# A change to a kernel

A Trainium2 kernel in raw Bass. Each change is traced through the code before it is run; then its result is given, and at the end why.

## The inputs

From the reference program:

~~~python
kernel_name = 'mk_lm_tower_d1_tok_ids768_r4_c7bfab'
~~~

The reference program's inputs, by name, type and shape:

~~~text
x: int32 [32, 128]
mask_BS_i1_0: int32 [32, 128]
pos_BS: int32 [32, 128]
L0_tok_word_emb: float32 [30522, 192]
L0_tok_pos_emb: float32 [128, 192]
L0_tok_type_emb: float32 [2, 192]
L0_tok_gamma: float32 [192]
L0_tok_beta: float32 [192]
L0_attn_Wk: float32 [192, 192]
L0_attn_Wq: float32 [192, 192]
L0_attn_Wv: float32 [192, 192]
L0_ffn_router_w: float32 [8, 192]
L0_ffn_w1: float32 [8, 512, 192]
L0_ffn_w2: float32 [8, 192, 512]
~~~

## The kernel

This version passes the check below. Parts that the changes do not touch are left out, as marked.

~~~python
import concourse.bass as bass
from concourse import mybir
from contextlib import ExitStack
def tower_kernel(nc, ids, pt_rows, word_emb, pos_emb, type_emb, gamma, beta,
                 wq, wk, wv_t, router_t, w1_t, w2_t, out):
    fp32, fp16, bf16, i32, u32 = (mybir.dt.float32, mybir.dt.float16, mybir.dt.bfloat16,
                                  mybir.dt.int32, mybir.dt.uint32)
    ALU = mybir.AluOpType
    ACT = mybir.ActivationFunctionType
    AX = mybir.AxisListType.X
    P = 128
    D = word_emb.shape[1]
    D2 = D - P
    TILES = ids.shape[1]
    TOKENS = TILES * P
    E = router_t.shape[1]
    I = w1_t.shape[1] // E
    IC = I // P
    TOP = 2
    CH = 4
    CHUNKS = TILES // CH
    PAIRS = TILES // 2
    XC = 2 * D
    ROW = XC + 4
    REGION = TOKENS + P
    SLOTS = (TOP * TOKENS + E * (P - 1)) // P
    SLOTS = SLOTS + (-SLOTS) % 4
    REST = E * P
    PADS = 2 * E
    TRASH = PADS * TOP * P
    LEAD = 2
    ctx = ExitStack()
    with ctx:
        def sb(name, shape, dt=fp32):
            return ctx.enter_context(nc.sbuf_tensor(name, shape, dt))
        def sem(name):
            return ctx.enter_context(nc.semaphore(name))
        sorted_rows = nc.dram_tensor("sorted_rows", (E * REGION + REST, ROW), fp16, kind="Internal").ap()
        y_rows = nc.dram_tensor("y_rows", (TOP * TOKENS + TRASH, D), fp32, kind="Internal").ap()
        stage = sb("stage", [P, E, 2, I])
        carved = [0]
        def carve(shape, dt=fp32):
            n = 1
            for x in shape:
                n *= x
            words = n if dt == fp32 else n // 2
            at, carved[0] = carved[0], carved[0] + words
            ap = stage[:].rearrange("p e a i -> p (e a i)")[:, at:at + words]
            ap = ap if dt == fp32 else ap.bitcast(dt)
            names = " ".join("abc"[:len(shape)])
            return ap.rearrange(f"p ({names}) -> p {names}", **dict(zip("abc", shape))) if len(shape) > 1 else ap
        ident = sb("ident", [P, P])
        ident16 = sb("ident16", [P, P], fp16)
        before = sb("before", [P, P], bf16)
        ones_b = sb("ones_b", [P, P], bf16)
        mean_w = sb("mean_w", [P, P])
        ones_f = sb("ones_f", [P, P])
        part = sb("part", [P, 2])
        part_i = sb("part_i", [P, 2], i32)
        iota_e = sb("iota_e", [P, E])
# ... lines 61 to 74 left out
        mv_w = sb("mv_w", [P, CH, 2])
        st_h = sb("st_h", [P, CH, 6])
        mv_h = sb("mv_h", [P, CH, 2])
        eps = sb("eps", [P, 2])
        root_ln = sb("root_ln", [P, 4, CH])
# ... lines 80 to 118 left out
        place = sb("place", [P, CH, E])
        place_k = sb("place_k", [P, TOP, CH, E])
        slot_f = sb("slot_f", [P, TOP, CH])
        slot = [sb(f"slot{n}", [P, TOP, CH], i32) for n in range(2)]
        w1 = sb("w1", [P, E, 4, I], fp16)
        w2 = sb("w2", [P, E, IC, 2, D], fp16)
        sq = sb("sq", [P, 3, 16])
        sqs = sb("sqs", [P, 7])
        scale_i = sb("scale_i", [P, 4, 2], i32)
        scale = sb("scale", [P, 8])
        cnt = sb("cnt", [P, E])
        cnt_i = sb("cnt_i", [P, E], i32)
        tiles_e = sb("tiles_e", [P, E])
        jump = sb("jump", [P, E])
        last_e = sb("last_e", [P, E])
        e_f = sb("e_f", [P, SLOTS])
        row_f = sb("row_f", [P, SLOTS])
        e_i = sb("e_i", [P, SLOTS], i32)
        row_i = sb("row_i", [P, SLOTS], i32)
        base_i = sb("base_i", [P, E], i32)
        xin = [carve((ROW,), fp16) for n in range(4)]
        xT = [carve((3, P), fp16) for n in range(2)]
        hs = [carve((I,)) for n in range(2)]
        hT = [carve((2, IC, P), fp16) for n in range(2)]
        y_lo = [carve((D,)) for n in range(2)]
        y_sb = [carve((D,)) for n in range(4)]
        y_to = [sb(f"y_to{n}", [P, 1], i32) for n in range(4)]
        imp = sb("imp", [P, E])
        bal = sb("bal", [P, TOP, TILES, E])
        wgt = sb("wgt", [P, TOP, TILES])
        wsum = sb("wsum", [P, TILES])
        junk = [bal[:].rearrange("p k t e -> p (k t e)").bitcast(bf16)[:, n * I:(n + 1) * I] for n in range(2)]
        word_f = word[:].rearrange("p t d -> p (t d)")
        n_pads = PADS * ROW // 2
        pads = word_f[:, 0:n_pads].rearrange("p (n r) -> p n r", n=PADS)
        passed = word_f[:, n_pads:n_pads + SLOTS * E].rearrange("p (t e) -> p t e", e=E)
        back = [word[:, 8 * n:8 * n + 8, :].rearrange("p (b k) d -> p b k d", k=2) for n in range(4)]
        STEPS = range(-8, PAIRS + 6)
        def chunk(k):
            return 0 <= k < CHUNKS
        def pair(j):
            return 0 <= j < PAIRS
        SUM_AT = {0: 1, 10: 2}
        AT_RANKS, AT_BATCH = CH * E, (2 * CH + 1) * E
        bank = [ctx.enter_context(nc.psum_tensor(f"bank{n}", [P, 512], fp32)) for n in range(8)]
        s_ids, s_small, s_attw, s_gb = sem("ids_in"), sem("small_in"), sem("attn_w_in"), sem("gb_in")
        s_w1in, s_w2in, s_rin = sem("w1_in"), sem("w2_in"), sem("router_in")
        s_word = [sem(f"words_in{n}") for n in range(2)]
        s_pt = [sem(f"pt_ids_in{n}") for n in range(2)]
        s_const = sem("const_ready")
        s_vc, s_ac, s_gc = sem("vector_step"), sem("squares_done"), sem("gpsimd_step")
        s_ac2 = sem("scalar_step")
        s_alone = sem("waits_alone")
        s_tab = sem("tables_ready")
        s_wqk, s_wqk_sb = sem("wqk_done"), sem("wqk_ready")
        s_oh, s_emb, s_embadd = sem("onehot_ready"), sem("emb_done"), sem("emb_added")
        s_wv, s_hv, s_coef = sem("word_variances_ready"), sem("h_variances_ready"), sem("coefs_ready")
        s_wg, s_hg, s_bg = sem("word_guesses_ready"), sem("h_guesses_ready"), sem("batch_guesses_ready")
        s_rowvar, s_bv = sem("rowvar_ready"), sem("batch_var_done")
        s_r2v, s_r2 = sem("second_variances_ready"), sem("second_guesses_ready")
        s_r2c, s_x2 = sem("second_coefs_ready"), sem("x2_ready")
        s_eps = sem("eps_ready")
        s_xn, s_xt, s_xtsb = sem("xn_ready"), sem("xnT_done"), sem("xnT_ready")
        s_g, s_gsb, s_v, s_vsb = sem("g_done"), sem("g_ready"), sem("v_done"), sem("v_ready")
        s_s, s_max, s_p = sem("scores_done"), sem("max_ready"), sem("p_ready")
        s_pt_, s_ptsb, s_o, s_res = sem("pT_done"), sem("pT_ready"), sem("o_done"), sem("residual_added")
        s_rows, s_x2t, s_x2tsb, s_lg = sem("rows_ready"), sem("x2T_done"), sem("x2T_ready"), sem("logits_done")
        s_lgx, s_ex, s_mk, s_rk = sem("logits_shifted"), sem("exp_ready"), sem("marks_ready"), sem("ranks_done")
        s_slot = sem("slots_ready")
        s_scat = [sem(f"scattered{n}") for n in range(4)]
        s_sq, s_sqs, s_scale = sem("squares_ready"), sem("squares_summed"), sem("scale_ready")
        s_whi, s_wlo = sem("w_high_ready"), sem("w_low_ready")
        s_plan, s_pads, s_pad = sem("plan_ready"), sem("padding_ready"), sem("padding_written")
        s_xin = [sem(f"x_in{n}") for n in range(4)]
        s_xft, s_xftsb, s_h1, s_hs = sem("xT_done"), sem("xT_ready"), sem("h_done"), sem("silu_ready")
        s_ht, s_hi, s_lo = sem("hT_done"), sem("hT_high_ready"), sem("hT_low_ready")
        s_y, s_ylo, s_ysb, s_to = sem("y_done"), sem("y_low_ready"), sem("y_ready"), sem("y_place_ready")
        s_ysc = [sem(f"y_scattered{n}") for n in range(4)]
        s_imp, s_wgt = sem("importance_done"), sem("weights_ready")
        s_back = [sem(f"y_back{n}") for n in range(4)]
        s_fin = sem("result_ready")
        s_out = [sem(f"result_out{n}") for n in range(4)]
        class Steps:
            def __init__(self, eng, s):
                self.eng, self.s, self.n = eng, s, 0
            def did(self, ins):
                self.n += 1
                ins.then_inc(self.s, 1)
                return self.n
            def wait(self, link=None):
                self.eng.wait_ge(self.s, self.n if link is None else link)
        def alone(eng):
            eng.sem_inc(s_alone, 1)
        def need(eng, s, n):
            if n > 0:
                eng.wait_ge(s, n)
        def mm(out_, lhsT, rhs, start, stop):
            return nc.tensor.matmul(out_, lhsT, rhs, start=start, stop=stop)
        def run_experts(eng, step):
            for t in range(4):
                step(t, t, 0)
            with eng.Fori(1, SLOTS // 4) as i:
                for q in range(4):
                    step(i * 4 + q, q, i * 4)
            for t in range(SLOTS, SLOTS + 3):
                step(t, t % 4, t - t % 4)
        block = ctx.enter_context(nc.Block())
        @block.sync
        def _(sp):
# ... lines 228 to 232 left out
            def chunk_ids(k):
                need(sp, s_oh, k - 1)
                sp.dma_start(pt_ids[k % 2][:], pt_rows[:, k, :, :].partition_broadcast(P)).then_inc(s_pt[k % 2], 16)
            chunk_ids(0)
# ... lines 237 to 282 left out
        def _(pool):
# ... lines 284 to 287 left out
            def words(c):
                need(pool, s_word[c % 2], 16 * CH * (c // 2))
                for t in range(c * CH, (c + 1) * CH):
                    gp.indirect_dma_start(word[:, t, :], None, word_emb,
                                          bass.IndirectOffsetOnAxis(ids_sb[:, t:t + 1], 0))\
                      .then_inc(s_word[c % 2], 16)
# ... lines 294 to 344 left out
        def _(pe):
# ... lines 346 to 348 left out
            def multiply_wq_wk():
                pe.wait_ge(s_attw, 6 * 16)
                for m, (lo, n) in enumerate(((0, P), (P, D2))):
                    mm(g[0:n, m * D:(m + 1) * D], wq_sb[:, 0, lo:lo + n], wk_sb[:, 0, :], True, False)
                    last = mm(g[0:n, m * D:(m + 1) * D], wq_sb[0:D2, 1, lo:lo + n], wk_sb[0:D2, 1, :], False, True)
                last.then_inc(s_wqk, 1)
            def embed(k, q):
                if q == 0:
                    pe.wait_ge(s_oh, k + 1)
                need(pe, s_embadd, 2 * k + q)
                for u in range(2):
                    dst = emb[:, u * D:(u + 1) * D]
                    t = slice((2 * q + u) * P, (2 * q + u + 1) * P)
                    for n in range(3):
                        mm(dst, onehot[:, 0, t], tab_p[n][:, 0, :], n == 0, False)
                    last = mm(dst, onehot[:, 1, t], type_p[:], False, True)
                last.then_inc(s_emb, 1)
            def batch_mean(k):
                pe.wait_ge(s_rowvar, k + 1)
                need(pe, s_lgx, k - 5 + 1)
                mm(small[:, AT_BATCH:AT_BATCH + CH], mean_w[:], rowvar[:], True, True).then_inc(s_bv, 1)
            def transpose_xn(j):
                par = j % 2
                pe.wait_ge(s_xn, j + 1)
                need(pe, s_xtsb, j)
                for u in range(2):
                    nc.tensor.transpose(xt[:, u * P:(u + 1) * P], xn[par][:, u, 0:P], ident[:])
                    last = nc.tensor.transpose(xt[0:D2, (2 + u) * P:(3 + u) * P], xn[par][:, u, P:D], ident[:])
                last.then_inc(s_xt, 1)
            def project(j):
                par = j % 2
                if j == 0:
                    pe.wait_ge(s_wqk_sb, 1)
                pe.wait_ge(s_xtsb, j + 1)
                need(pe, s_gsb, j)
                for m, (lo, n) in enumerate(((0, P), (P, D2))):
                    dst = g[0:n, m * 2 * P:(m + 1) * 2 * P]
                    mm(dst, wqk[:, 0, lo:lo + n], xnT[par][:, 0, :], True, False)
                    last = mm(dst, wqk[0:D2, 1, lo:lo + n], xnT[par][0:D2, 1, :], False, True)
                last.then_inc(s_g, 1)
                need(pe, s_vsb, j)
                for u in range(2):
                    dst = v[:, u * D:(u + 1) * D]
                    mm(dst, xnT[par][:, 0, u * P:(u + 1) * P], wv_sb[:, 0, :], True, False)
                    last = mm(dst, xnT[par][0:D2, 1, u * P:(u + 1) * P], wv_sb[0:D2, 1, :], False, True)
                last.then_inc(s_v, 1)
            def scores(j):
                par = j % 2
                pe.wait_ge(s_gsb, j + 1)
                need(pe, s_ptsb, j)
                for u in range(2):
                    dst, c = s[:, u * P:(u + 1) * P], slice(u * P, (u + 1) * P)
                    mm(dst, gT[par][:, 0, c], xnT[par][:, 0, c], True, False)
                    last = mm(dst, gT[par][0:D2, 1, c], xnT[par][0:D2, 1, c], False, True)
                last.then_inc(s_s, 1)
            def transpose_p(j):
                pe.wait_ge(s_p, j + 1)
                for u in range(2):
                    last = nc.tensor.transpose(s[:, (2 + u) * P:(3 + u) * P], pr[j % 2][:, u, :], ident[:])
                last.then_inc(s_pt_, 1)
            def attend(j):
                par = j % 2
                need(pe, s_res, j)
                if j in SUM_AT:
                    n = SUM_AT[j]
                    pe.wait_ge(s_sqs, n + 1)
                    mm(o[:, 2 * D:2 * D + 1], ones_f[:], sqs[:, n:n + 1], True, True)
                pe.wait_ge(s_ptsb, j + 1)
                pe.wait_ge(s_vsb, j + 1)
                for u in range(2):
                    last = mm(o[:, u * D:(u + 1) * D], prT[par][:, u, :], v_sb[par][:, u, :], True, True)
                last.then_inc(s_o, 1)
            x2t = x2t_b[:].bitcast(fp16)
            def transpose_rows(r, q):
                pe.wait_ge(s_rows, r + 1)
                need(pe, s_x2tsb, 2 * r + q)
                for u in range(2):
                    for k in range(3):
                        at = (3 * u + k) * P
                        last = nc.tensor.transpose(x2t[:, at:at + P],
                                                   rows[r % 4][:, 2 * q + u, k * P:(k + 1) * P], ident16[:])
                last.then_inc(s_x2t, 1)
            def logits(r):
                need(pe, s_slot, r)
                need(pe, s_bg, min(r + 5, CHUNKS))
                for t in range(CH):
                    pe.wait_ge(s_x2tsb, 2 * r + t // 2 + 1)
                    for k, (a, b) in enumerate(((0, 0), (1, 0), (0, 1), (2, 2), (2, 3))):
                        last = mm(small[:, t * E:(t + 1) * E], x2T[:, t, a, :], rt[:, b, :], k == 0, k == 4)
                last.then_inc(s_lg, 1)
            def ranks(r):
                pe.wait_ge(s_mk, r + 1)
                need(pe, s_bg, min(r + 6, CHUNKS))
                at = AT_RANKS
                mm(small[:, at:at + (CH + 1) * E], before[:], marks[:].rearrange("p t e -> p (t e)"), True, False)
                for t in range(CH):
                    last = mm(small[:, at + (t + 1) * E:at + (CH + 1) * E], ones_b[:],
                              marks[:, t:t + 1, :].to_broadcast([P, CH - t, E]), False, t == CH - 1)
                last.then_inc(s_rk, 1)
            pe.wait_ge(s_sqs, 1)
            mm(o[:, 2 * D:2 * D + 1], ones_f[:], sqs[:, 0:1], True, True).then_inc(s_sq, 1)
            for j in STEPS:
                c = j // 2
                if j == -3:
                    multiply_wq_wk()
                if pair(j):
                    scores(j)
                if pair(j - 1):
                    attend(j - 1)
                if j % 2 == 0:
                    if chunk(c + 4):
                        embed(c + 4, 0)
                    if pair(j + 1):
                        project(j + 1)
                    if chunk(c - 2):
                        transpose_rows(c - 2, 0)
                    if chunk(c + 2):
                        batch_mean(c + 2)
                    if pair(j):
                        transpose_p(j)
                    if chunk(c - 2):
                        transpose_rows(c - 2, 1)
                    if pair(j + 2):
                        transpose_xn(j + 2)
                    if chunk(c - 3):
                        ranks(c - 3)
                else:
                    if pair(j + 1):
                        project(j + 1)
                    if chunk(c + 4):
                        embed(c + 4, 1)
                    if chunk(c - 2):
                        logits(c - 2)
                    if pair(j):
                        transpose_p(j)
                    if pair(j + 2):
                        transpose_xn(j + 2)
            xt_b = bank[0][:].bitcast(fp16)
            h_b, ht_b, y_b = [bank[1], bank[2]], [bank[3], bank[4]], [bank[5], bank[6]]
            for x in (s_xft,):
                pe.sem_inc(x, 4)
            for x in (s_h1, s_ht, s_y):
                pe.sem_inc(x, LEAD)
            w1_f = w1[:].rearrange("p e a i -> p (e a i)")
            w2_f = w2[:].rearrange("p e c a d -> p (e c a d)")
            def load_experts(at):
                return nc.values_load_multi_w_load_instructions(
                    e_i[0:1, bass.ds(at, 4)], engines=(mybir.EngineType.PE,), min_val=0, max_val=E - 1,
                    skip_runtime_bounds_check_because="the plan keeps it below E")[1]
            def experts(t, q, r):
                fixed = isinstance(t, int)
                if fixed and t == 0:
                    loaded[0] = (None,) * 4 + tuple(load_experts(0))
                if fixed and t == SLOTS:
                    loaded[0] = tuple(load_experts(SLOTS - 4)) + (None,) * 4
                if not fixed and q == 0:
                    loaded[0] = tuple(load_experts(r - 4)) + tuple(load_experts(r))
                if not fixed or 1 <= t <= SLOTS:
                    e = loaded[0][4 + q - 1]
                    pe.wait_ge(s_xftsb, t + LEAD)
                    pe.wait_ge(s_hs, t - 1 + LEAD - 1)
                    for k, (a, b) in enumerate(((0, 0), (1, 0), (0, 1), (2, 2), (2, 3))):
                        last = mm(h_b[(q - 1) % 2][:], xT[(q - 1) % 2][:, a, :],
                                  w1_f[:, bass.ds(e * (4 * I) + b * I, I)], k == 0, k == 4)
                    last.then_inc(s_h1, 1)
                if not fixed or t < SLOTS:
                    pe.wait_ge(s_xin[q], r * 4 + 16)
                    pe.wait_ge(s_xftsb, t + LEAD)
                    for k in range(3):
# ... lines 518 to 544 left out
        def _(dve):
# ... lines 546 to 548 left out
            def refine(n, var, eps_value):
                y, t = root_0[:, n, :], root_t[:, n, :]
                did(ve.scalar_tensor_tensor(out=t, in0=y, scalar=-0.5, in1=y, op0=ALU.mult, op1=ALU.mult)); wait()
                did(ve.scalar_tensor_tensor(out=t, in0=var, scalar=eps_value, in1=t, op0=ALU.add, op1=ALU.mult)); wait()
                return did(ve.scalar_tensor_tensor(out=root[:, n, :], in0=t, scalar=1.5, in1=y,
                                                   op0=ALU.add, op1=ALU.mult))
# ... lines 555 to 564 left out
            did(ve.tensor_scalar(part_i[:, 1:2], part_i[:, 0:1], 31, None, ALU.bitwise_and)); wait()
            did(ve.tensor_copy(part[:], part_i[:])); wait()
            ve.nop().then_inc(s_tab, 1)
            dve.wait_ge(s_gb, 32)
            u0, sh = scale_i, 23
            sc = scale[:].bitcast(i32)
            def exponent(dst, src, mul, add):
                did(ve.tensor_scalar(dst, src, mul, add, ALU.mult, ALU.add)); wait()
                did(ve.tensor_scalar(dst, dst, sh, None, ALU.arith_shift_left)); wait()
            def exponent_of(n):
                u = u0[:, n, 0:1]
                did(ve.tensor_copy(sqs[:, 3 + n:4 + n], bank[4][:, 2 * D:2 * D + 1])); wait()
                did(ve.tensor_scalar(u, sqs[:, 3 + n:4 + n].bitcast(i32), 24, None, ALU.logical_shift_right)); wait()
                return u
            def low(dst, src, hi, by):
                return ve.scalar_tensor_tensor(out=dst, in0=src, scalar=by, in1=hi, op0=ALU.mult, op1=ALU.subtract)
            def sum_squares(n, squares, cols):
                dve.wait_ge(s_ac, squares)
                ve.reduce_sum(sqs[:, n:n + 1], sq[:, n, 0:cols], axis=AX).then_inc(s_sqs, 1)
            def w1_scales():
                u = exponent_of(1)
                exponent(sc[:, 0:1], u, -1.0, 202.0)
                exponent(sc[:, 1:2], u, 1.0, 52.0)
                exponent(sc[:, 4:5], u, -1.0, 198.0)
                exponent(sc[:, 5:6], u, 1.0, 56.0)
                ve.nop().then_inc(s_scale, 1)
            def w2_scales():
                u = exponent_of(2)
                exponent(sc[:, 2:3], u, -1.0, 202.0)
                exponent(sc[:, 3:4], u, 1.0, 52.0)
                did(ve.tensor_tensor(scale[:, 6:7], scale[:, 3:4], scale[:, 5:6], ALU.mult)); wait()
                ve.nop().then_inc(s_scale, 1)
            def keep_wqk():
                dve.wait_ge(s_wqk, 1)
                did(ve.tensor_copy(wqk[:, 0, :], bank[1][:, 0:D]))
                did(ve.tensor_copy(wqk[0:D2, 1, :], bank[1][0:D2, D:2 * D])); wait()
                ve.nop().then_inc(s_wqk_sb, 1)
            w2_s = stage[:].rearrange("p e a i -> p (e a i)")[:, 0:E * IC * D].rearrange("p (e c d) -> p e c d", e=E, c=IC)
            def weights(j, part):
                if j == 0 and part == 0:
                    sum_squares(1, 17, 16)
                if 3 <= j < 7:
                    if part == 0:
                        dve.wait_ge(s_whi, j - 2)
                    n = 4 * (j - 3) + part
                    e, k = n // 2, n % 2
                    done = did(low(w1[:, e, 2 * k + 1, :], stage[:, e, k, :], w1[:, e, 2 * k, :], scale[:, 0:1]))
                    if part == 3:
                        wait(done)
                        ve.nop().then_inc(s_wlo, 1)
                if j == 10 and part == 0:
                    sum_squares(2, 33, 16)
                if 13 <= j < 17 and part % 2 == 0:
                    if part == 0:
                        dve.wait_ge(s_whi, 4 + j - 12)
                    e = 2 * (j - 13) + part // 2
                    done = did(low(w2[:, e, :, 1, :], w2_s[:, e], w2[:, e, :, 0, :], scale[:, 2:3]))
                    if part == 2:
                        wait(done)
                        ve.nop().then_inc(s_wlo, 1)
            sum_squares(0, 1, 1)
            dve.wait_ge(s_sq, 1)
            u = exponent_of(0)
            exponent(sqs[:, 6:7].bitcast(i32), u, -1.0, 202.0)
            exponent(sc[:, 7:8], u, 1.0, 52.0)
            for k in range(2):
                did(ve.tensor_scalar(rt[:, 2 * k, :], rt_f[:, k, :], sqs[:, 6:7], None, ALU.mult))
            wait()
            for k in range(2):
                did(low(rt[:, 2 * k + 1, :], rt_f[:, k, :], rt[:, 2 * k, :], sqs[:, 6:7]))
            wait()
            ve.nop().then_inc(s_wlo, 2)
            def one_hots(k):
                need(dve, s_emb, 2 * k)
                dve.wait_ge(s_pt[k % 2], 16 * (k // 2 + 1))
                did(ve.tensor_scalar(onehot[:, 0, :], pt_ids[k % 2][:, 0, :], part[:, 0:1], None, ALU.is_equal))
                ve.tensor_scalar(onehot[:, 1, :], pt_ids[k % 2][:, 1, :], part[:, 1:2], None, ALU.is_equal)\
                    .then_inc(s_oh, 1)
            def add_words(k, q):
                t = CH * k + 2 * q
                dve.wait_ge(s_word[k % 2], 16 * CH * (k // 2 + 1))
                dve.wait_ge(s_emb, 2 * k + q + 1)
                ve.tensor_tensor(word[:, t:t + 2, :], word[:, t:t + 2, :],
                                 bank[5][:, 0:2 * D].rearrange("p (u d) -> p u d", u=2), ALU.add).then_inc(s_embadd, 1)
                return 2 * k + q + 1
            def word_stats(k, q, added):
                dve.wait_ge(s_embadd, added)
                for u in range(2):
                    last = did(ve.bn_stats(st_w[:, 2 * q + u, :], word[:, CH * k + 2 * q + u, :]))
                return last
            def aggregate(mv, st, done, ready):
                wait(done)
                for t in range(CH):
                    last = did(ve.bn_aggr(mv[:, t, :], st[:, t, :]))
                wait(last)
                ve.nop().then_inc(ready, 1)
            def gamma_part(k):
                dve.wait_ge(s_wg, k + 1)
                refine(0, mv_w[:, :, 1], 1e-12)
                for t in range(CH):
                    last = did(ve.scalar_tensor_tensor(out=word[:, CH * k + t, :], in0=word[:, CH * k + t, :],
                                                       scalar=mv_w[:, t, 0:1], in1=gb[:, 0, :],
                                                       op0=ALU.subtract, op1=ALU.mult))
                return last
            def beta_part(k, done):
                wait(done)
                for t in range(CH):
                    last = did(ve.scalar_tensor_tensor(out=h[:, CH * k + t, :], in0=word[:, CH * k + t, :],
                                                       scalar=root[:, 0, t:t + 1], in1=gb[:, 1, :],
                                                       op0=ALU.mult, op1=ALU.add))
                return last
            def h_stats(k, done):
                wait(done)
                for t in range(CH):
                    last = did(ve.bn_stats(st_h[:, t, :], h[:, CH * k + t, :]))
                return last
            def row_variance(k):
                dve.wait_ge(s_hg, k + 1)
                wait(refine(1, mv_h[:, :, 1], 1e-5))
                did(ve.tensor_tensor(root_t[:, 1, :], root[:, 1, :], root[:, 1, :], ALU.mult)); wait()
                ve.tensor_tensor(rowvar[:], root_t[:, 1, :], mv_h[:, :, 1], ALU.mult).then_inc(s_rowvar, 1)
            def coefs(k):
                tiles = slice(CH * k, CH * (k + 1))
                dve.wait_ge(s_bg, k + 1)
                wait(refine(2, batch_var[:], 1e-5))
                did(ve.tensor_tensor(coef1[:, tiles], root[:, 1, :], root[:, 2, :], ALU.mult)); wait()
                ve.scalar_tensor_tensor(out=shift1[:, tiles], in0=mv_h[:, :, 0], scalar=-1.0, in1=coef1[:, tiles],
                                        op0=ALU.mult, op1=ALU.mult).then_inc(s_coef, 1)
            def row_max(j):
                dve.wait_ge(s_s, j + 1)
                need(dve, s_p, j - 1)
                ve.tensor_reduce(nmax[j % 2][:], bank[3][:, 0:2 * P].rearrange("p (u k) -> p u k", u=2),
                                 axis=AX, op=ALU.max, negate=True).then_inc(s_max, 1)
            def residual(j):
# ... lines 699 to 701 left out
                dve.wait_ge(s_o, j + 1)
                if j in SUM_AT:
                    (w1_scales if SUM_AT[j] == 1 else w2_scales)()
                wait(r)
                for u in range(2):
# ... lines 707 to 711 left out
            def residual_stats(j):
                for u in range(2):
                    last = did(ve.bn_stats(st2[j % 2][:, u, :], h[:, 2 * j + u, :]))
                return last
            def residual_aggr(j, done):
                wait(done)
                for u in range(2):
                    last = did(ve.bn_aggr(mv2[:, 2 * j + u, :], st2[j % 2][:, u, :]))
                if j % 2:
                    wait(last)
                    ve.nop().then_inc(s_r2v, 1)
            def second_coefs(r):
                m = mv2[:, CH * r:CH * (r + 1), :]
                dve.wait_ge(s_r2, r + 1)
                wait(refine(3, m[:, :, 1], 1e-5))
                ve.scalar_tensor_tensor(out=shift2[:], in0=m[:, :, 0], scalar=-1.0, in1=root[:, 3, :],
                                        op0=ALU.mult, op1=ALU.mult).then_inc(s_r2c, 1)
            segs = ((0, P, 0, P), (P, D, 2 * P, 2 * P + D2))
            def row_parts(r):
                row = rows[r % 4]
                dve.wait_ge(s_x2, r + 1)
                need(dve, s_scat[r % 4], 16 * TOP * CH * (r // 4))
                for a, b, lo, hi in segs:
                    last = did(ve.tensor_copy(row[:, :, lo:hi], x2[:, :, a:b]))
                wait(last)
                for a, b, lo, hi in segs:
                    last = did(ve.tensor_tensor(row[:, :, lo + b - a:hi + b - a], x2[:, :, a:b], row[:, :, lo:hi],
                                                ALU.subtract))
                wait(last)
                ve.nop().then_inc(s_rows, 1)
            def shift_logits(r):
                dve.wait_ge(s_lg, r + 1)
                lgp = bank[7][:, 0:CH * E].rearrange("p (t e) -> p t e", t=CH)
                did(ve.tensor_reduce(lmax[:], lgp, axis=AX, op=ALU.max)); wait()
                ve.tensor_tensor(lg[:], lgp, lmax[:].unsqueeze(2).to_broadcast([P, CH, E]), ALU.subtract)\
                    .then_inc(s_lgx, 1)
            def choose(r):
# ... lines 749 to 765 left out
                did(ve.tensor_copy(meta[:, :, D], idxf[:, :, 0]))
                did(ve.tensor_copy(meta[:, :, D + 1], token2[:, tiles]))
                did(ve.tensor_copy(top_p[:, :, tiles].rearrange("p k t -> p t k"), top8[:, :, 0:TOP]))
                wait(last)
                ve.tensor_tensor(marks[:, 0:CH, :], picked[:, 0, tiles, :], picked[:, 1, tiles, :], ALU.add)\
                    .then_inc(s_mk, 1)
            def find_places(r):
                tiles = slice(CH * r, CH * (r + 1))
                dve.wait_ge(s_rk, r + 1)
                rk = bank[7][:, CH * E:(2 * CH + 1) * E].rearrange("p (t e) -> p t e", e=E)
                did(ve.tensor_tensor(place[:], rk[:, 0:CH, :], base[:].unsqueeze(1).to_broadcast([P, CH, E]), ALU.add))
                wait()
                for k in range(TOP):
                    last = did(ve.tensor_tensor(place_k[:, k, :, :], place[:], picked[:, k, tiles, :], ALU.mult))
                did(ve.tensor_tensor(base[:], base[:], rk[:, CH, :], ALU.add))
                wait(last)
                did(ve.reduce_sum(slot_f[:], place_k[:], axis=AX)); wait()
                need(dve, s_scat[(r - 2) % 4], 16 * TOP * CH * ((r - 2) // 4 + 1))
                ve.tensor_copy(slot[r % 2][:], slot_f[:]).then_inc(s_slot, 1)
            one_hots(0)
            for j in STEPS:
                c = j // 2
                if j == -3:
                    keep_wqk()
                if pair(j - 1):
                    residual(j - 1)
                    residual_aggr(j - 1, residual_stats(j - 1))
                weights(j, 0)
                if j % 2 == 0:
                    if chunk(c + 2):
                        row_variance(c + 2)
                    if chunk(c + 3):
                        gamma_end = gamma_part(c + 3)
                    if chunk(c - 3):
                        choose(c - 3)
                    weights(j, 1)
                    if chunk(c + 4):
                        word_stats(c + 4, 0, add_words(c + 4, 0))
                    weights(j, 2)
                    if pair(j + 1):
                        row_max(j + 1)
                else:
                    if chunk(c + 2):
                        coefs(c + 2)
                    if chunk(c - 3):
                        find_places(c - 3)
                    if chunk(c - 1):
                        second_coefs(c - 1)
                    if chunk(c + 3):
                        aggregate(mv_h, st_h, h_stats(c + 3, beta_part(c + 3, gamma_end)), s_hv)
                    weights(j, 1)
                    if chunk(c - 2):
                        shift_logits(c - 2)
                    if chunk(c + 4):
                        aggregate(mv_w, st_w, word_stats(c + 4, 1, add_words(c + 4, 1)), s_wv)
                    if chunk(c + 5):
                        one_hots(c + 5)
                    weights(j, 2)
                    if pair(j + 1):
                        row_max(j + 1)
                    if chunk(c - 1):
                        row_parts(c - 1)
                weights(j, 3)
            wait()
            did(ve.tensor_copy(base_i[:], base[:]))
            did(ve.tensor_scalar(cnt[:], iota_e[:], float(-REGION), float(P - 1), ALU.mult, ALU.add)); wait()
            did(ve.tensor_tensor(cnt_i[:], base[:], cnt[:], ALU.add)); wait()
            did(ve.tensor_scalar(cnt_i[:], cnt_i[:], 7, None, ALU.logical_shift_right)); wait()
            did(ve.tensor_copy(tiles_e[:], cnt_i[:])); wait()
            did(ve.tensor_tensor(upto[:], upto[:], tiles_e[:].unsqueeze(1).to_broadcast([P, E, E]), ALU.mult))
            did(ve.tensor_scalar(jump[:], tiles_e[:], float(-P), float(REGION), ALU.mult, ALU.add)); wait()
            did(ve.reduce_sum(last_e[:], upto[:], axis=AX)); wait()
            did(ve.tensor_tensor(passed, tile_no[:].unsqueeze(2).to_broadcast([P, SLOTS, E]),
                                 last_e[:].unsqueeze(1).to_broadcast([P, SLOTS, E]), ALU.is_ge)); wait()
            did(ve.reduce_sum(e_f[:], passed, axis=AX)); wait()
            did(ve.tensor_scalar(e_f[:], e_f[:], float(E - 1), None, ALU.min))
            did(ve.tensor_tensor(passed, passed, jump[:].unsqueeze(1).to_broadcast([P, SLOTS, E]), ALU.mult)); wait()
            did(ve.tensor_copy(e_i[:], e_f[:]))
            did(ve.reduce_sum(row_f[:], passed, axis=AX)); wait()
            did(ve.scalar_tensor_tensor(out=row_i[:], in0=tile_no[:], scalar=float(P), in1=row_f[:],
                                        op0=ALU.mult, op1=ALU.add)); wait()
            ve.nop().then_inc(s_plan, 1)
            dve.sem_inc(s_lo, LEAD)
            dve.sem_inc(s_ysb, LEAD)
            dve.sem_inc(s_to, 4)
            def experts(t, q, r):
                fixed = isinstance(t, int)
                if not fixed or t >= 3:
                    m = (q - 3) % 4
                    dve.wait_ge(s_y, t - 3 + 1 + LEAD)
                    dve.wait_ge(s_ylo, t - 3 + 1)
                    ve.scalar_tensor_tensor(out=y_sb[m][:], in0=bank[5 + m % 2][:, 0:D], scalar=scale[:, 6:7],
# ... lines 858 to 896 left out
        def _(act):
            ac = nc.scalar
            links = Steps(act, s_ac2)
            def square_room(n):
                if n >= 2:
                    act.wait_ge(s_ac, n - 1)
            def guess(n, var, eps_col, done):
                links.did(ac.activation(root_ln[:, n, :], var, ACT.Ln, bias=eps[:, eps_col:eps_col + 1])); links.wait()
                ac.activation(root_0[:, n, :], root_ln[:, n, :], ACT.Exp, scale=-0.5).then_inc(done, 1)
            def embedding_guess(k):
                act.wait_ge(s_wv, k + 1)
                guess(0, mv_w[:, :, 1], 0, s_wg)
            def first_guess(k):
                act.wait_ge(s_hv, k + 1)
                guess(1, mv_h[:, :, 1], 1, s_hg)
            def batch_guess(k):
                act.wait_ge(s_bv, k + 1)
                links.did(ac.copy(batch_var[:], bank[7][:, AT_BATCH:AT_BATCH + CH])); links.wait()
                guess(2, batch_var[:], 1, s_bg)
            def second_guess(r):
                act.wait_ge(s_r2v, r + 1)
                guess(3, mv2[:, CH * r:CH * (r + 1), 1], 1, s_r2)
            def normalise(j):
                act.wait_ge(s_coef, j // 2 + 1)
                need(act, s_xt, j - 1)
                for u in range(2):
                    t = 2 * j + u
                    last = ac.activation(xn[j % 2][:, u, :], h[:, t, :], ACT.Identity, scale=coef1[:, t:t + 1],
                                         bias=shift1[:, t:t + 1])
                last.then_inc(s_xn, 1)
            def keep_xnT(j):
                act.wait_ge(s_xt, j + 1)
                need(act, s_s, j - 1)
                need(act, s_v, j - 1)
                ac.copy(xnT[j % 2][:, 0, :], bank[0][:, 0:2 * P])
                ac.copy(xnT[j % 2][0:D2, 1, :], bank[0][0:D2, 2 * P:4 * P]).then_inc(s_xtsb, 1)
            def keep_g(j):
                act.wait_ge(s_g, j + 1)
                need(act, s_s, j - 1)
                ac.copy(gT[j % 2][:, 0, :], bank[1][:, 0:2 * P])
                ac.copy(gT[j % 2][0:D2, 1, :], bank[1][0:D2, 2 * P:4 * P]).then_inc(s_gsb, 1)
            def keep_v(j):
                act.wait_ge(s_v, j + 1)
                need(act, s_o, j - 1)
                ac.copy(v_sb[j % 2][:].rearrange("p u d -> p (u d)"), bank[2][:, 0:2 * D]).then_inc(s_vsb, 1)
            def softmax(j):
                par = j % 2
                act.wait_ge(s_max, j + 1)
                need(act, s_pt_, j - 1)
                need(act, s_res, j - 1)
                for u in range(2):
                    last = ac.activation(pr[par][:, u, :], bank[3][:, u * P:(u + 1) * P], ACT.Exp,
                                         bias=nmax[par][:, u:u + 1], accum_out=rsum[par][:, u:u + 1])
                last.then_inc(s_p, 1)
            def keep_pT(j):
                act.wait_ge(s_pt_, j + 1)
                need(act, s_o, j - 1)
                ac.copy(prT[j % 2][:].rearrange("p u k -> p (u k)"), bank[3][:, 2 * P:4 * P]).then_inc(s_ptsb, 1)
            def second_norm(r):
                act.wait_ge(s_r2c, r + 1)
                need(act, s_rows, r)
                for t in range(CH):
                    last = ac.activation(x2[:, t, :], h[:, CH * r + t, :], ACT.Identity, scale=root[:, 3, t:t + 1],
                                         bias=shift2[:, t:t + 1])
                last.then_inc(s_x2, 1)
            def keep_x2T(r, q):
                need(act, s_lg, r)
                act.wait_ge(s_x2t, 2 * r + q + 1)
                ac.copy(x2T[:, 2 * q:2 * q + 2, :, :].rearrange("p u k t -> p (u k t)"),
                        bank[6][:].bitcast(fp16)[:, 0:6 * P]).then_inc(s_x2tsb, 1)
            def exp_logits(r):
                act.wait_ge(s_lgx, r + 1)
                ac.activation(lg[:], lg[:], ACT.Exp, scale=scale[:, 7:8]).then_inc(s_ex, 1)
            w2_s = stage[:].rearrange("p e a i -> p (e a i)")[:, 0:E * IC * D].rearrange("p (e c d) -> p e c d", e=E, c=IC)
            def square_w1(n):
                square_room(1 + n)
                ac.activation(junk[(1 + n) % 2], stage[:, n // 2, n % 2, :], ACT.Square,
                              accum_out=sq[:, 1, n:n + 1]).then_inc(s_ac, 1)
            def square_w2(n):
                square_room(17 + n)
                ac.activation(junk[(17 + n) % 2][:, 0:2 * D].rearrange("p (c d) -> p c d", c=2),
                              w2_s[:, n // 2, 2 * (n % 2):2 * (n % 2) + 2], ACT.Square,
                              accum_out=sq[:, 2, n:n + 1]).then_inc(s_ac, 1)
            def weights(j):
                if -4 <= j < 0:
                    act.wait_ge(s_w1in, 48)
                    for n in range(4 * (j + 4), 4 * (j + 5)):
                        square_w1(n)
                if 2 <= j < 6:
                    act.wait_ge(s_scale, 1)
                    for n in range(4 * (j - 2), 4 * (j - 1)):
                        e, k = n // 2, n % 2
                        last = ac.activation(w1[:, e, 2 * k, :], stage[:, e, k, :], ACT.Copy, scale=scale[:, 0:1])
                    last.then_inc(s_whi, 1)
                if 8 <= j < 10:
                    act.wait_ge(s_w2in, 16)
                    for n in range(8 * (j - 8), 8 * (j - 7)):
                        square_w2(n)
                if 12 <= j < 16:
                    act.wait_ge(s_scale, 2)
                    for e in range(2 * (j - 12), 2 * (j - 11)):
                        last = ac.activation(w2[:, e, :, 0, :], w2_s[:, e], ACT.Copy, scale=scale[:, 2:3])
                    last.then_inc(s_whi, 1)
            nc.scalar.preload_act_table_set("natural_log_exp_and_others")
            act.wait_ge(s_eps, 2)
            act.wait_ge(s_rin, 48)
            ac.activation(junk[0][:, 0:2 * E], rt_f[:].rearrange("p a e -> p (a e)"), ACT.Square,
                          accum_out=sq[:, 0, 0:1]).then_inc(s_ac, 1)
            for j in STEPS:
                c = j // 2
                if pair(j):
                    softmax(j)
                if j % 2 == 0:
                    if chunk(c + 3):
                        embedding_guess(c + 3)
                    if chunk(c + 2):
                        first_guess(c + 2)
                    if chunk(c - 3):
                        exp_logits(c - 3)
                if pair(j + 1):
                    keep_g(j + 1)
                    keep_v(j + 1)
                if pair(j + 2):
                    normalise(j + 2)
                if j % 2 == 0:
                    if chunk(c - 2):
                        keep_x2T(c - 2, 0)
                    if chunk(c + 2):
                        batch_guess(c + 2)
                if pair(j):
                    keep_pT(j)
                if j % 2 == 0 and chunk(c - 2):
                    keep_x2T(c - 2, 1)
                if pair(j + 2):
                    keep_xnT(j + 2)
                if chunk(c - 1):
                    if j % 2 == 0:
                        second_guess(c - 1)
                    else:
                        second_norm(c - 1)
                weights(j)
            for x in (s_xftsb, s_hs):
                act.sem_inc(x, LEAD)
            def experts(t, q, r):
                fixed = isinstance(t, int)
                if not fixed or 1 <= t <= SLOTS:
                    par = (q - 1) % 2
                    act.wait_ge(s_h1, t + LEAD)
                    act.wait_ge(s_ht, t - 1 + LEAD - 1)
                    ac.activation(hs[par][:], bank[1 + par][:], ACT.Silu, scale=scale[:, 1:2]).then_inc(s_hs, 1)
                if not fixed or t < SLOTS:
                    act.wait_ge(s_xft, t + 1 + 4)
                    act.wait_ge(s_h1, t + 1)
                    ac.copy(xT[q % 2][:].rearrange("p k t -> p (k t)"), bank[0][:].bitcast(fp16)[:, 0:3 * P])\
                      .then_inc(s_xftsb, 1)
                if not fixed or t >= 3:
                    par = (q - 3) % 2
                    act.wait_ge(s_y, t - 3 + 1 + LEAD)
                    act.wait_ge(s_ysb, t - 5 + 1 + LEAD)
                    ac.activation(y_lo[par][:], bank[5 + par][:, D:2 * D], ACT.Copy, scale=scale[:, 6:7]).then_inc(s_ylo, 1)
                if not fixed or 1 <= t <= SLOTS:
                    par = (q - 1) % 2
                    act.wait_ge(s_ht, t + LEAD)
                    act.wait_ge(s_y, t)
                    ac.activation(hT[par][:, 0, :, :].rearrange("p c k -> p (c k)"), bank[3 + par][:], ACT.Copy,
                                  scale=scale[:, 4:5]).then_inc(s_hi, 1)
            run_experts(act, experts)
            out_v = out.rearrange("b p d -> p b d")
            for g in range(TILES // 4):
                act.wait_ge(s_fin, g + 1)
                act.dma_start(out_v[:, 4 * g:4 * g + 4, :], h[:, 4 * g:4 * g + 4, :]).then_inc(s_out[g % 4], 16)
            for g in range(4):
                act.wait_ge(s_out[g], 32)
def kernel(x, mask_BS_i1_0, pos_BS, L0_tok_word_emb, L0_tok_pos_emb, L0_tok_type_emb, L0_tok_gamma,
           L0_tok_beta, L0_attn_Wk, L0_attn_Wq, L0_attn_Wv, L0_ffn_router_w, L0_ffn_w1, L0_ffn_w2):
    import numpy as np
    import concourse.bacc as bacc
    from concourse.bass_utils import run_bass_kernel_spmd
    B, S = x.shape
    E, I, D = L0_ffn_w1.shape
# ... lines 1077 to 1095 left out
    args = [nc.dram_tensor(k, v.shape, mybir.dt.from_np(v.dtype), kind="ExternalInput").ap()
            for k, v in arrays.items()]
    out = nc.dram_tensor("out", (B, S, D), mybir.dt.float32, kind="ExternalOutput").ap()
# ... lines 1099 to 1102 left out
~~~

## The check

Each version is built for the chip and then run in the instruction-level simulator with its race detector on. The run must end, and the outputs must be finite and agree with the reference within bounds. A version can fail by a data race, a semaphore race, a deadlock, NaN or inf, wrong values, a read of memory that it has not written, or a refusal by the build. The simulator fills memory that was never written with NaN and refuses most reads of bytes that still belong to an earlier tile. The race detector takes semaphore waits and drains, with what follows from them, as order. Queue order serves between TensorE's matmuls and transposes, except in the row-tile case below; on another engine it does not order a compute instruction's write after an earlier compute instruction's read, whatever the distance. It also counts as data races, when nothing orders them, two engines on one PSUM bank and 32-partition quadrant, reads included; two matmuls from different row tiles of one tiling mode into one bank and quadrant; and two Pool instructions in which different Q7 cores both read or both write the same 16 partitions, the cores being counted from each operand's start partition. A wait on an engine's compute instruction covers its earlier compute instructions. Most reads of SBUF or PSUM bytes last written under another tensor's name are refused, padding included.

## Change 1, to the kernel above

~~~diff
--- before.py
+++ after.py
@@ -158,7 +158,7 @@
             return 0 <= k < CHUNKS
         def pair(j):
             return 0 <= j < PAIRS
-        SUM_AT = {0: 1, 10: 2}
+        SUM_AT = {0: 1, 12: 2}
         AT_RANKS, AT_BATCH = CH * E, (2 * CH + 1) * E
         bank = [ctx.enter_context(nc.psum_tensor(f"bank{n}", [P, 512], fp32)) for n in range(8)]
         s_ids, s_small, s_attw, s_gb = sem("ids_in"), sem("small_in"), sem("attn_w_in"), sem("gb_in")
@@ -462,17 +462,17 @@
                         project(j + 1)
                     if chunk(c - 2):
                         transpose_rows(c - 2, 0)
-                    if chunk(c + 2):
-                        batch_mean(c + 2)
                     if pair(j):
                         transpose_p(j)
                     if chunk(c - 2):
                         transpose_rows(c - 2, 1)
                     if pair(j + 2):
                         transpose_xn(j + 2)
+                    if chunk(c + 2):
+                        batch_mean(c + 2)
+                else:
                     if chunk(c - 3):
                         ranks(c - 3)
-                else:
                     if pair(j + 1):
                         project(j + 1)
                     if chunk(c + 4):
@@ -612,12 +612,12 @@
                     if part == 3:
                         wait(done)
                         ve.nop().then_inc(s_wlo, 1)
-                if j == 10 and part == 0:
+                if j == 12 and part == 0:
                     sum_squares(2, 33, 16)
-                if 13 <= j < 17 and part % 2 == 0:
+                if 15 <= j < 19 and part % 2 == 0:
                     if part == 0:
-                        dve.wait_ge(s_whi, 4 + j - 12)
-                    e = 2 * (j - 13) + part // 2
+                        dve.wait_ge(s_whi, 4 + j - 14)
+                    e = 2 * (j - 15) + part // 2
                     done = did(low(w2[:, e, :, 1, :], w2_s[:, e], w2[:, e, :, 0, :], scale[:, 2:3]))
                     if part == 2:
                         wait(done)
@@ -805,14 +805,17 @@
                     if pair(j + 1):
                         row_max(j + 1)
                 else:
-                    if chunk(c + 2):
-                        coefs(c + 2)
-                    if chunk(c - 3):
-                        find_places(c - 3)
                     if chunk(c - 1):
                         second_coefs(c - 1)
                     if chunk(c + 3):
-                        aggregate(mv_h, st_h, h_stats(c + 3, beta_part(c + 3, gamma_end)), s_hv)
+                        done = h_stats(c + 3, beta_part(c + 3, gamma_end))
+                    if chunk(c - 3):
+                        find_places(c - 3)
+                    if chunk(c + 2):
+                        coefs(c + 2)
+                    if chunk(c + 3):
+                        need(dve, s_coef, c + 3)
+                        aggregate(mv_h, st_h, done, s_hv)
                     weights(j, 1)
                     if chunk(c - 2):
                         shift_logits(c - 2)
@@ -988,13 +991,13 @@
                         e, k = n // 2, n % 2
                         last = ac.activation(w1[:, e, 2 * k, :], stage[:, e, k, :], ACT.Copy, scale=scale[:, 0:1])
                     last.then_inc(s_whi, 1)
-                if 8 <= j < 10:
+                if 8 <= j < 12:
                     act.wait_ge(s_w2in, 16)
-                    for n in range(8 * (j - 8), 8 * (j - 7)):
+                    for n in range(4 * (j - 8), 4 * (j - 7)):
                         square_w2(n)
-                if 12 <= j < 16:
+                if 14 <= j < 18:
                     act.wait_ge(s_scale, 2)
-                    for e in range(2 * (j - 12), 2 * (j - 11)):
+                    for e in range(2 * (j - 14), 2 * (j - 13)):
                         last = ac.activation(w2[:, e, :, 0, :], w2_s[:, e], ACT.Copy, scale=scale[:, 2:3])
                     last.then_inc(s_whi, 1)
             nc.scalar.preload_act_table_set("natural_log_exp_and_others")
@@ -1021,14 +1024,14 @@
                 if j % 2 == 0:
                     if chunk(c - 2):
                         keep_x2T(c - 2, 0)
-                    if chunk(c + 2):
-                        batch_guess(c + 2)
                 if pair(j):
                     keep_pT(j)
                 if j % 2 == 0 and chunk(c - 2):
                     keep_x2T(c - 2, 1)
                 if pair(j + 2):
                     keep_xnT(j + 2)
+                if j % 2 == 0 and chunk(c + 2):
+                    batch_guess(c + 2)
                 if chunk(c - 1):
                     if j % 2 == 0:
                         second_guess(c - 1)
~~~

### Trace

1. Hunks in order.
   - `SUM_AT` moves the w2 scale sum from pair 10 to pair 12 (bank 4 column 2D, `s_sqs`, `s_scale`).
   - PE: `batch_mean(c + 2)` moves to the end of the even step, and `ranks(c - 3)` to the start of the odd step (bank 7, `s_bv`, `s_rk`).
   - DVE `weights`: `sum_squares(2, 33, 16)` at j=12, w2 low parts at j=15..18.
   - DVE odd step: order becomes `second_coefs`, `h_stats`, `find_places`, `coefs`, a wait on `s_coef`, `aggregate` (`mv_h`, `st_h`).
   - ACT `weights`: w2 squares at j=8..11, four each; w2 high parts at j=14..17.
   - ACT even step: `batch_guess(c + 2)` moves behind `keep_xnT(j + 2)`.

2. Sizes. The last waits `act.wait_ge(s_out[g], 32)` mean two stores per semaphore, so TILES//4 = 8, TILES = 32, CHUNKS = 8, PAIRS = 16. STEPS is range(-8, 22), last j=21. Sixteen w1 squares as `n // 2, n % 2` give E = 8.

3. Does the square count still reach 33? ACT increments `s_ac` once for the router and 16 times for w1, giving 17. For w2, j=8 covers n=0..3, j=10 n=8..11, j=11 n=12..15, giving 33 at the end of ACT step 11. `square_room(17 + n)` waits for 16+n, met by earlier increments. All 16 columns of `sq[:, 2, :]` are written before the reduction, which waits with `dve.wait_ge(s_ac, squares)`.

4. Does the sum reach PE and return without a cycle? DVE step 12 raises `s_sqs` to 3. `attend(12)` runs in PE step 13 and waits `s_sqs, n + 1` = 3. DVE `residual(12)` in step 13 waits `s_o` 13, then `w2_scales` reads bank 4 column 2D and raises `s_scale` to 2. The next write of bank 4 is `attend(13)`, held by `need(pe, s_res, j)` = 13. Nothing in ACT step 11 depends on DVE step 12. The chain is acyclic.

5. w2 splitting. ACT j=14 waits `s_scale` 2, set in DVE step 13, and raises `s_whi` to 5 for e=0,1; j=17 raises it to 8 for e=6,7. DVE j=15 waits 4+15-14 = 5 and handles e=0,1; j=18 waits 8 and handles e=6,7. Indices agree, and j=18 lies inside STEPS. Reuse of `stage` by the carved buffers: `s_plan` is raised after the loop, behind `wait(done)` for the lows, which follow the highs through `s_whi`. The lines that load into `xin` are left out. `junk` lies in `bal`; squares end at ACT step 11 instead of 9, and the writers of `bal` are left out too.

6. Bank 7, PE against ACT. Can `ranks` write while `batch_guess` reads? PE order is now `batch_mean(c+2)`, then in the odd step `ranks(c-3)`, then `logits(c-2)`. `ranks` has `need(pe, s_bg, min(r + 6, CHUNKS))`, with r=c-3 that is c+3, which is exactly the completion of `batch_guess(c+2)`. `logits` with r=c-2 asks the same number. For c<2, without either, the next writer is `batch_mean(c+3)`; its `s_rowvar` comes from DVE after `coefs(c+2)` waited `s_bg` c+3. Each case is covered.

7. Bank 7, DVE against the others. `batch_mean(c+2)` needs `s_lgx` c-2, that is `shift_logits(c-3)` in the preceding odd step, and `find_places(c-4)` precedes that on DVE. ACT's read follows `s_bv`, so DVE's older reads are ordered before it. `find_places(c-3)` waits `s_rk`, after `ranks`, after `s_bg`. `logits(c-2)` needs `s_slot` c-2, raised by `find_places(c-3)`. `ranks` waits `s_mk`, behind `shift_logits(c-3)` on DVE. Two readers are never concurrent.

8. Written bits. Per the Trainium skill's PSUM page, `first_mm` clears the bits of the whole bank in the written quadrants. Do any open groups get interleaved? `ranks` issues its start matmul and four adds consecutively; `logits` groups and `batch_mean` are each contiguous. None is split by the move.

9. Deadlock in the even step. ACT: `keep_xnT(j+2)` waits `s_xt` j+3, and PE now issues `transpose_xn(j+2)` before `batch_mean`. `transpose_xn` waits `s_xn`; `normalise(j+2)` is earlier on ACT and needs `s_coef` c+2, from `coefs(c+1)` one odd step before. `transpose_p(j)` needs only `softmax(j)`. `batch_mean` needs `row_variance(c+2)`, which needs `first_guess(c+2)`, earlier on ACT, needing `s_hv` from the previous odd step. Every edge points back.

10. Deadlock in the odd step. PE `ranks(c-3)` waits `s_mk` from `choose` (left out in part) in the DVE even step and `s_bg` from ACT's even step. Before it, `scores(j)` and `attend(j-1)` need only `keep_g(j)`, `keep_pT(j-1)` and older residuals. DVE: `second_coefs(c-1)` waits `s_r2` from ACT's even end, whose `s_r2v` comes from `residual_aggr` of pair 2c-1 in the even step. `find_places` then waits `s_rk`, issued by PE before `logits`; `coefs` waits `s_bg`. The slot copy's `s_scat` wait is unchanged. Last trip: c=10, j=21, `ranks(7)` and `find_places(7)` both run.

11. Does `aggregate` overwrite `mv_h` while `coefs` reads it? `wait(done)` now names an earlier instruction, so it no longer covers `coefs`. The added `need(dve, s_coef, c + 3)` waits for the increment on the `shift1` instruction of `coefs(c+2)`, which is the last reader. At c=-3 the argument is 0 and no reader exists; at c=4, `coefs(6)` raises 7. Earlier reads in `row_variance` precede it on DVE.

12. `st_h` is read after `wait(done)` and rewritten only after the prior `aggregate` waited on `last`. `root[:, 0]` is read in `beta_part` after `wait(gamma_end)`. `second_coefs` rewrites `root[:, 3]` and `shift2`; ACT's old readers are covered by `s_x2`, waited for in `row_parts(c-2)` of the previous odd step, and DVE's own read by the waits inside `refine`. In `find_places`, the final `wait()` after `reduce_sum` covers `base`. `refine(2)` uses its own row of `root_t`.

13. `rowvar` is rewritten at the next even step, after `coefs` waited `s_bg`, hence after PE read it. ACT's `batch_var` rewrite follows `s_bv`, after that same DVE point. The later issue keeps this chain.

14. Weighing: no printed line shows a fault. The riskiest new access is the `bn_aggr` write of `mv_h` after `coefs`, closed by `need(dve, s_coef, c + 3)`; bank 7 is closed by the `s_bg` waits. The remaining doubt is the hidden users of `bal` and `stage`. The forecast is that the version passes.

Verdict before the run: it passes the check (chance of passing: 90 in 100).

### Result

The version passed the check.

## Why change 1 passed

A near version failed with a data race:

~~~text
RaceCondition: Single-core race (core 0)
WRITE(mv_h) without proper synchronization with prior op READ(mv_h) which is DVE instruction #97, but this WRITE is only synchronized with DVE instructions through #96.
Prior Instruction I-2632 : DVE TensorScalarPtr wait:S[vector_step]>=86 out=[dt.float32@shift1_set:[[32, 128], [1, 4]]] in=[dt.float32@mv_h_set:[[8, 128], [2, 4]], -1, dt.float32@coef1_set:[[32, 128], [1, 4]]] op0=AluOpType.mult reverse0=False op1=AluOpType.mult reverse1=False apply_transpose=False is_tensor_scalar_addr=False is_scalar_tensor_tensor=True is_tensor_tensor_scan=False negate_second_output=False  update:S[coefs_ready]++1
[cut]
~~~

From that version to this one:

~~~diff
--- before.py
+++ after.py
@@ -815,4 +815,5 @@
                         coefs(c + 2)
                     if chunk(c + 3):
+                        need(dve, s_coef, c + 3)
                         aggregate(mv_h, st_h, done, s_hv)
                     weights(j, 1)
~~~

The likeliest break was the new order in DVE's odd step. `coefs(c + 2)` now runs after `h_stats`. Its last instruction reads `in0=mv_h[:, :, 0]` and increments `s_coef`; `aggregate` then overwrites `mv_h` with `bn_aggr`.

`wait(done)` in `aggregate` names an `h_stats` instruction issued before `coefs`. In the earlier kernel `h_stats` came after `coefs`, so the same wait covered the read, since a wait on an engine's compute instruction covers its earlier compute instructions.

The near version lacked only `need(dve, s_coef, c + 3)`. Its message names the pair's read: a `TensorScalarPtr` writing `shift1_set`, reading `mv_h_set`, updating `coefs_ready`, DVE instruction #97. The write to `mv_h` was synchronized only through #96.

With the line, DVE waits for the increment made by that read. At c=4, `coefs(6)` raises `s_coef` to 7 = c + 3; at c=-3 the argument is 0 and no earlier read exists.

The deciding rule is the check's, shown by the message: queue order on DVE does not order a write after an earlier read. Among the waits that hold the moved bank 7 accesses are the `s_bg` waits in `ranks` and `logits`; breaking those was not run.

On a chip. No chip run of this version is shown, and a pass in the simulator leaves that open.

The trace in hindsight. Step 11 decided it: it saw that `wait(done)` no longer covers `coefs` and closed that with the `s_coef` wait, the line whose absence failed in the near version.

Step 10 is false in "need only `keep_g(j)`, `keep_pT(j-1)` and older residuals": `attend` also has `pe.wait_ge(s_vsb, j + 1)`, and `attend(12)` waits for `s_sqs` 3. Both come from earlier work (`keep_v`, DVE step 12), so no cycle follows.

Step 5 left the writers of `bal` and the load into `xin` open, and step 10 rested partly on `choose`; step 4 relied on increments of `s_res` in left-out lines. The pass settles these for the simulator.

To carry over. When a DVE reader is moved behind the instruction that a later overwrite waits on, check that the overwrite also waits on the moved reader's own increment or on that of a later DVE compute instruction, or comes behind an explicit DVE drain.
